# Patch and text embedding, scan-based token mixing, top-2 expert layer

A Trainium2 kernel in raw Bass, and a series of changes to it. Each change is traced through the code, then its result is given.

The kernel runs two rounds of two samples each: every round embeds patches and tokens, mixes them with scans on the vector engine, normalises the result into `nrm2` and picks two of eight experts per token. Pool scatters the rows of `nrm2` by indirect DMA into cleared slots of `slot_x`, 30 tiles of 128 rows per round. An expert phase then takes all 60 tiles through `xin`, two transposes, two matmul stages and `yo`, with separate buffers per parity and one PSUM bank per stage and parity, and stores the answers in `slot_y`. Pool gathers the answers back, and the vector engine adds them to `h` before the output DMAs. All order between engines and DMA queues comes from counting semaphores such as `scattered`, `zeros_in`, `xt_mm`, `yo_ready` and `y_out`.

## The inputs

The reference program's inputs, by name, type and shape:

~~~text
x: float32 [4, 3, 224, 224]
x_txt: int32 [4, 512]
L0_tok_W: float32 [192, 768]
L0_tok_b: float32 [192]
L0_txt_basin_coords: float32 [32000, 64]
L0_txt_proj_w: float32 [192, 64]
L0_txt_norm_w: float32 [192]
L0_attn_time_decay: float32 [192]
L0_attn_time_first: float32 [192]
L0_attn_time_mix_k: float32 [1, 1, 192]
L0_attn_time_mix_v: float32 [1, 1, 192]
L0_attn_time_mix_r: float32 [1, 1, 192]
L0_attn_Wk: float32 [192, 192]
L0_attn_Wv: float32 [192, 192]
L0_attn_Wr: float32 [192, 192]
L0_attn_Wo: float32 [192, 192]
L0_ffn_Wg: float32 [192, 8]
L0_ffn_W1: float32 [8, 192, 384]
L0_ffn_b1: float32 [8, 384]
L0_ffn_W2: float32 [8, 384, 192]
L0_ffn_b2: float32 [8, 192]
~~~

## The kernel

This version passes the check below. Parts that the changes do not touch are left out, as marked.

~~~python
import concourse.bass as bass
from concourse import mybir
from contextlib import ExitStack
B, CH, HW, PATCH = 4, 3, 224, 16
D, PD, BASIN, VOCAB = 192, CH * PATCH * PATCH, 64, 32000
NP_, NT = (HW // PATCH) ** 2, 512
T = NP_ + NT
E, H = 8, 384
DA, DB = 128, D - 128
PAIR = 2
ROUNDS = B // PAIR
KP, KH, MOVE = PD // 128, H // 128, T // 2
TILES = [(0, NP_ // 2), (NP_ // 2, NP_ // 2)] + [(NP_ + 128 * j, 128) for j in range(NT // 128)]
NTILE = len(TILES)
NIMG = NP_ // 2
K = 2
EXP_TILES = -(-PAIR * T // 128)
SLOT_TILES = (K * PAIR * T + E * 127) // 128
SLOTS = SLOT_TILES * ROUNDS * 128
EPS, LN_EPS, RMS_EPS, MAXNORM = 1e-15, 1e-5, 1e-8, 1.0 - 0.004
ZMAX = 1.0 - 1e-7
def build(nc, xp, tokw, tokb, ids, basin, projt, normw, chan, attwa, attwb,
          w1a, w1b, w2, b2, wga, wgb, out, slot_x, slot_y):
    fp32, i32, u32 = mybir.dt.float32, mybir.dt.int32, mybir.dt.uint32
    ALU, ACT, AX = mybir.AluOpType, mybir.ActivationFunctionType, mybir.AxisListType
    ctx = ExitStack()
    with ctx:
        def sb(name, shape, dt=fp32):
            return ctx.enter_context(nc.sbuf_tensor(name, shape, dt))
        def sem(name):
            return ctx.enter_context(nc.semaphore(name))
# ... lines 32 to 65 left out
        x3 = sb("x3", [128, 3, T + 1])
        xm = sb("xm", [128, 3, 3, T])
        zb = sb("zb", [128, 2, T])
        kvr = sb("kvr", [128, 3, 3, T])
        kvrf = kvr[:].rearrange("p m l t -> p (m l t)")
        NPX = KP * PAIR * NP_
        xsq, xp_s = (kvrf[:, n * NPX:(n + 1) * NPX].rearrange("p (k c) -> p k c", k=KP) for n in range(2))
        osc = sb("osc", [128, T + 1])
        psc = sb("psc", [128, T + 1])
        qsc = sb("qsc", [128, T + 1])
        dif = sb("dif", [128, 4, T])
        ex = sb("ex", [128, 4, T])
        exf = ex[:].rearrange("p s t -> p (s t)")
        emb = exf[:, 0:PAIR * 4 * D].rearrange("p (j d) -> p j d", d=D)
        rowt = exf[0:BASIN, PAIR * 4 * D:PAIR * 4 * (D + 128)].rearrange("p (j n) -> p j n", n=128)
        nrm = exf[:, 0:PAIR * NTILE * D].rearrange("p (n d) -> p n d", d=D)
        bv = sb("bv", [128, T])
        num = sb("num", [128, T])
        scr, scra = num[:, 0:D], num[:, D:2 * D]
        nu2 = sb("nu2", [128, T])
        den = sb("den", [128, T])
        ys = kvr[:, 0]
        na, nb, gatet = xm[:, 0, 0:PAIR, :], xm[0:DB, 1, 0:PAIR, :], xm[0:E, 2, 0:PAIR, :]
        sc = sb("sc", [128, PAIR * NTILE, E])
        m8 = sb("m8", [128, PAIR * NTILE, 8])
        i8 = sb("i8", [128, PAIR * NTILE, 8], u32)
# ... lines 92 to 99 left out
        thr = sb("thr", [128, EXP_TILES])
        siota = sb("siota", [1, SLOT_TILES])
        rmask = sb("rmask", [128, E, PAIR * NTILE])
        cnt = sb("cnt", [128, 4, E, PAIR * NTILE])
        per_e = sb("per_e", [128, 5, E])
        over = sb("over", [128, E, EXP_TILES])
        le = cnt[0:1].rearrange("p a e n -> p (a e n)")[:, 0:SLOT_TILES * E].rearrange("p (s e) -> p s e", e=E)
        emf = sb("emf", [1, SLOT_TILES])
        slot0 = sb("slot0", [128, 1])
        posf = sb("posf", [128, K, PAIR * NTILE])
        emap = sb("emap", [1, ROUNDS * SLOT_TILES], i32)
        pos = sb("pos", [128, K * PAIR * NTILE], u32)
        pos_all = sb("pos_all", [128, ROUNDS, K * PAIR * NTILE], u32)
        prob_all = sb("prob_all", [128, ROUNDS, K, PAIR * NTILE])
        posg = sb("posg", [128, ROUNDS, K * PAIR * NTILE], u32)
        diff = dif[:].rearrange("p s t -> p (s t)")
        def pair_of(start, width):
            return [diff[:, start + n * width:start + (n + 1) * width] for n in range(2)]
        xin, hid, xta, xtb, hidt, yo = (pair_of(a, w) for a, w in
                                        ((0, D), (384, H), (1152, 128), (1408, 128), (1664, H), (2432, D)))
        NYG = K * PAIR * NTILE
        yg = [f[:, 0:NYG * D].rearrange("p (n d) -> p n d", d=D)
              for f in (xm[:].rearrange("p m l t -> p (m l t)"), kvrf)]
        NZ = SLOT_TILES * ROUNDS // 4
        zeros = xm[:].rearrange("p m l t -> p (m l t)")[:, 0:NZ * D]
        bank = [ctx.enter_context(nc.psum_tensor(f"bank{n}", [128, 512], fp32)) for n in range(8)]
        ids_in, emb_w_in, att_w_in, ffn_w_in = sem("ids_in"), sem("emb_w_in"), sem("att_w_in"), sem("ffn_w_in")
# ... lines 127 to 141 left out
        gt_mm, gt_ready, bias_mm, bias_added = sem("gt_mm"), sem("gt_ready"), sem("bias_mm"), sem("bias_added")
        zeros_set, zeros_in, mask_ready, rank_mm = sem("zeros_set"), sem("zeros_in"), sem("mask_ready"), sem("rank_mm")
        pos_ready, scattered, emap_ready = sem("pos_ready"), sem("scattered"), sem("emap_ready")
        x_in = [sem("x_in0"), sem("x_in1")]
        y_out = [sem("y_out0"), sem("y_out1")]
        xt_mm, xt_ready, up_mm, hid_ready = sem("xt_mm"), sem("xt_ready"), sem("up_mm"), sem("hid_ready")
        ht_mm, ht_ready, down_mm, yo_ready = sem("ht_mm"), sem("ht_ready"), sem("down_mm"), sem("yo_ready")
        y_added = sem("y_added")
        posg_ready, gathered, h_final = sem("posg_ready"), [sem("gathered0"), sem("gathered1")], sem("h_final")
        IMG_T = [(b * NTILE + t, b * NP_ + t * NIMG) for b in range(PAIR) for t in range(2)]
        TXT_T = [b * NTILE + 2 + j for b in range(PAIR) for j in range(4)]
        ALL_T = [(b, t, *TILES[t]) for b in range(PAIR) for t in range(NTILE)]
        TRG = [(b, t0, t1, TILES[t0][0], sum(TILES[t][1] for t in range(t0, t1)))
               for b in range(PAIR) for t0, t1 in ((0, 4), (4, 6))]
        LN = 2
        NG = 2 * len(TRG)
        NKVR = 3 * 3 * 2
        NSLOT = ROUNDS * SLOT_TILES
        NALL = PAIR * NTILE
        VEC = 107
        block = ctx.enter_context(nc.Block())
        def hr(i, g, p):
            return h[0:p, bass.ds(i * NALL + g, 1), :].rearrange("p o d -> p (o d)")
        def cleared(n):
            return slot_x[n * NZ * 128:(n + 1) * NZ * 128, :].rearrange("(p j) d -> p (j d)", p=128)
        @block.sync
        def _(sp):
            sp.dma_start(ids_s[:], ids).then_inc(ids_in, 16)
            for dst, src in ((tokw_s, tokw), (tokb_s, tokb.partition_broadcast(128)),
                             (normw_s, normw.partition_broadcast(128)), (projt_s, projt)):
                sp.dma_start(dst[:], src).then_inc(emb_w_in, 16)
            for dst, src in ((chan_s, chan), (attwa_s, attwa), (attwb_s, attwb)):
                sp.dma_start(dst[:], src).then_inc(att_w_in, 16)
            for dst, src in ((w1a_s, w1a), (w1b_s, w1b), (w2_s, w2), (b2_s, b2), (wga_s, wga), (wgb_s, wgb)):
                sp.dma_start(dst[:], src).then_inc(ffn_w_in, 16)
            sp.wait_ge(zeros_set, 1)
            for n in range(3):
                sp.dma_start(cleared(n), zeros).then_inc(zeros_in, 16)
            def load(s, par):
                sp.dma_start(xin[par], slot_x[bass.ds(s * 128, 128), :]).then_inc(x_in[par], 16)
            def store(s, par):
                sp.wait_ge(yo_ready, s + 1)
                sp.dma_start(slot_y[bass.ds(s * 128, 128), :], yo[par]).then_inc(y_out[par], 16)
            sp.wait_ge(scattered, 16 + 16 * NYG)
            sp.wait_ge(ys_ready, ROUNDS * 3)
            load(0, 0)
            load(1, 1)
            with sp.Fori(0, SLOT_TILES // 2 - 1) as q:
                for par in range(2):
                    s = q * 2 + par
                    sp.wait_ge(xt_mm, s + 1)
                    load(s + 2, par)
                    store(s, par)
            sp.wait_ge(scattered, 16 + 16 * NYG * ROUNDS)
            with sp.Fori(SLOT_TILES // 2 - 1, NSLOT // 2 - 1) as q:
                for par in range(2):
                    s = q * 2 + par
                    sp.wait_ge(xt_mm, s + 1)
                    load(s + 2, par)
                    store(s, par)
            store(NSLOT - 2, 0)
            store(NSLOT - 1, 1)
            with sp.Fori(0, ROUNDS) as i:
                sp.wait_ge(h_final, i + 1)
                for b in range(PAIR):
                    for kind in (slice(0, 2), slice(2, NTILE)):
                        t0, p = TILES[kind][0]
                        n = len(TILES[kind])
                        dst = out[bass.ds(i * PAIR + b, 1), t0:t0 + n * p, :].rearrange("o (t p) d -> p (o t) d", p=p)
                        sp.dma_start(dst, h[0:p, bass.ds(i * NALL + b * NTILE + kind.start, n), :]).then_inc(out_done, 16)
            sp.wait_ge(out_done, 16 * 2 * PAIR * ROUNDS)
        @block.gpsimd
        def _(pool):
            nc.gpsimd.memset(ones[:], 1.0).then_inc(pool_c, 1)
            nc.gpsimd.memset(ident[:], 0.0).then_inc(pool_c, 1)
            nc.gpsimd.iota(eiota[:], [[1, E]], base=0, channel_multiplier=0,
                           allow_small_or_imprecise_dtypes=True).then_inc(pool_c, 1)
            pool.wait_ge(pool_c, 3)
            nc.gpsimd.affine_select(out=ident[:], in_=ident[:], compare_op=ALU.not_equal, fill=1.0, base=0,
                                    pattern=[[-1, 128]], channel_multiplier=1).then_inc(pool_c, 1)
            nc.gpsimd.memset(zeros, 0.0).then_inc(zeros_set, 1)
            pool.wait_ge(idc_ready, 1)
            for j in range(B * 4):
                nc.gpsimd.indirect_dma_start(
                    out=rows[:, j, :], out_offset=None, in_=basin,
                    in_offset=bass.IndirectOffsetOnAxis(ap=idc[:, j:j + 1], axis=0)).then_inc(rows_in, 16)
            pool.wait_ge(zeros_set, 1)
            pool.dma_start(cleared(3), zeros).then_inc(scattered, 16)
            nc.gpsimd.memset(all1[:], 1.0).then_inc(pool_c, 1)
            nc.gpsimd.memset(vmask[:], 1.0).then_inc(pool_c, 1)
            nc.gpsimd.iota(thr[:], [[128, EXP_TILES]], base=0, channel_multiplier=0,
                           allow_small_or_imprecise_dtypes=True).then_inc(pool_c, 1)
            nc.gpsimd.iota(siota[:], [[1, SLOT_TILES]], base=0, channel_multiplier=0,
                           allow_small_or_imprecise_dtypes=True).then_inc(pool_c, 1)
            pool.wait_ge(pool_c, 8)
            nc.gpsimd.affine_select(out=before[:], in_=all1[:], compare_op=ALU.is_gt, fill=0.0, base=0,
                                    pattern=[[1, 128]], channel_multiplier=-1).then_inc(pool_c, 1)
# ... lines 239 to 242 left out
            with pool.Fori(0, ROUNDS) as i:
                for l in range(3):
                    g = i * 3 + l
                    pool.wait_ge(dif_ready, g + 1)
                    nc.gpsimd.tensor_tensor(carryp[:, 0:1], ones[0:1, :], ones[0:1, :], op=ALU.mult)
                    for s in range(2):
                        nc.gpsimd.tensor_scalar(dif[:, 2 + s, :], dif[:, s, :], 3e38, 0.0, op0=ALU.min, op1=ALU.max)\
                            .then_inc(clip_ready, 1)
                    for s in range(2):
                        nc.gpsimd.tensor_scalar(dif[:, s, :], dif[:, s, :], 0.0, -3e38, op0=ALU.min, op1=ALU.max)\
                            .then_inc(clip_ready, 1)
                    pool.wait_ge(ex_ready, g * 4 + 4)
                    nc.gpsimd.tensor_tensor(nu2[:], ex[:, 3, :], kvr[:, 1, l, :], op=ALU.mult).then_inc(t2_ready, 1)
                pool.wait_ge(zeros_in, 16 * 3)
                pool.wait_ge(scattered, 16)
                pool.wait_ge(pos_ready, i + 1)
                nc.gpsimd.tensor_tensor(carryp[:, 1:2], ones[0:1, :], ones[0:1, :], op=ALU.mult)
                for n, (b, t, off, p) in enumerate(ALL_T):
                    for k in range(K):
                        c = k * NALL + n
                        nc.gpsimd.indirect_dma_start(
                            out=slot_x, out_offset=bass.IndirectOffsetOnAxis(ap=pos[0:p, c:c + 1], axis=0),
                            in_=nrm2[0:p, n, :], in_offset=None).then_inc(scattered, 16)
            for i in range(ROUNDS):
                pool.wait_ge(posg_ready, 1)
                for par in range(2):
                    pool.wait_ge(y_out[par], 16 * SLOT_TILES // 2 * (i + 1))
                for n, (b, t, off, p) in enumerate(ALL_T):
                    for k in range(K):
                        c = k * NALL + n
                        nc.gpsimd.indirect_dma_start(
                            out=yg[i][0:p, c, :], out_offset=None, in_=slot_y[0:(i + 1) * SLOT_TILES * 128, :],
                            in_offset=bass.IndirectOffsetOnAxis(ap=posg[0:p, i, c:c + 1], axis=0))\
                            .then_inc(gathered[i], 16)
        @block.scalar
        def _(act):
            with act.Fori(0, ROUNDS) as i:
                act.wait_ge(o_mm, i * NALL + 1)
                act.dma_start(xp_s[:], xp[:, :, bass.ds(i * PAIR * NP_, PAIR * NP_)]).then_inc(xp_in, 16)
                act.wait_ge(xp_in, 16 * i + 16)
                nc.scalar.activation(xsq, xp_s[:], ACT.Square).then_inc(xsq_ready, 1)
# ... lines 284 to 296 left out
                for q in range(4):
                    act.wait_ge(a_vec, i * 4 + 4)
                    if q:
                        act.wait_ge(img_S, i * 8 + 4 + q)
                    nc.scalar.activation(scra[0:NIMG, :], hr(i, IMG_T[q][0], NIMG), ACT.Square,
                                         accum_out=st[:, 20, q:q + 1]).then_inc(img_S, 1)
                act.wait_ge(img_S, i * 8 + 8)
# ... lines 304 to 316 left out
                def layer_norm(n, dst):
                    act.wait_ge(var_ready, i * LN + n + 1)
                    nc.scalar.activation(rstd[:], mv[:, :, 1], ACT.Sqrt, bias=eps_s[:, 0:1]).then_inc(std_ready, 1)
                    for g in range(NG):
                        act.wait_ge(tr_mm, (i * LN + n) * NG + g + 1)
                        b, _, _, c0, cn = TRG[g // 2]
                        src = bank[g][0:DA if g % 2 == 0 else DB, 0:cn]
                        nc.scalar.activation(dst(b, g % 2, c0, cn), src, ACT.Copy).then_inc(tr_done, 1)
# ... lines 325 to 337 left out
                for n in range(NKVR):
                    m, l, half = n // 6, n // 2 % 3, n % 2
                    act.wait_ge(kvr_mm, i * NKVR + n + 1)
                    nc.scalar.activation(kvr[:, m, l, half * MOVE:half * MOVE + MOVE], bank[n % 8][:, 0:MOVE],
                                         ACT.Exp if m == 2 else ACT.Copy,
                                         scale=-1.0 if m == 2 else 1.0).then_inc(kvr_ready, 1)
                for l in range(3):
                    g = i * 3 + l
                    for s, (src, sign) in enumerate(((2, -1.0), (3, -1.0), (0, 1.0), (1, 1.0))):
                        act.wait_ge(clip_ready, g * 4 + s + 1)
                        nc.scalar.activation(ex[:, EXI[s], :], dif[:, src, :], ACT.Exp, scale=sign).then_inc(ex_ready, 1)
                layer_norm(1, lambda b, part, c0, cn: (na if part == 0 else nb)[:, b, c0:c0 + cn])
                act.wait_ge(gap_ready, i + 1)
                nc.scalar.activation(pr[:, 1, :], pr[:, 0, :], ACT.Exp).then_inc(e2_ready, 1)
                for g in range(len(TRG)):
                    act.wait_ge(gt_mm, i * len(TRG) + g + 1)
                    b, _, _, c0, cn = TRG[g]
                    nc.scalar.activation(gatet[:, b, c0:c0 + cn], bank[g][0:E, 0:cn], ACT.Copy).then_inc(gt_ready, 1)
            def gelu(s, par, first=False):
                act.wait_ge(up_mm, s + 1)
                if not first:
                    act.wait_ge(ht_mm, s - 1)
                nc.scalar.activation(hid[par], bank[2 + par][:, 0:H], ACT.Gelu).then_inc(hid_ready, 1)
            def answer(s, par, first=False):
                act.wait_ge(down_mm, s + 1)
                if not first:
                    act.wait_ge(y_out[par], y_stored(s, par))
                nc.scalar.activation(yo[par], bank[6 + par][:, 0:D], ACT.Copy).then_inc(yo_ready, 1)
            def y_stored(s, par):
                return s * 8 - 8 * par
# ... lines 368 to 381 left out
        def _(pe):
            pe.wait_ge(pool_c, 4)
            pe.wait_ge(emb_w_in, 16 * 4)
            with pe.Fori(0, ROUNDS) as i:
# ... lines 386 to 411 left out
                def transposes(n):
                    for g in range(NG):
                        b, t0, t1, c0, _ = TRG[g // 2]
                        f0, fn = (0, DA) if g % 2 == 0 else (DA, DB)
                        for t in range(t0, t1):
                            if g % 2 == 0:
                                pe.wait_ge(nrm_ready, (i * LN + n) * NALL + b * NTILE + t + 1)
                            off, p = TILES[t]
                            last = nc.tensor.transpose(bank[g][0:fn, off - c0:off - c0 + p],
                                                       (nrm, nrm2)[n][0:p, b * NTILE + t, f0:f0 + fn], ident[0:p, 0:p])
                        last.then_inc(tr_mm, 1)
                transposes(0)
                pe.wait_ge(att_w_in, 16 * 3)
                for n in range(NKVR):
                    m, l, half = n // 6, n // 2 % 3, n % 2
                    pe.wait_ge(xm_ready, i * 9 + 3 * m + 3)
                    if n >= 8:
                        pe.wait_ge(kvr_ready, i * NKVR + n - 7)
                    cols = slice(half * MOVE, half * MOVE + MOVE)
                    outs = [(l, 0, DA, 0)] if l < 2 else [(b, DA, D, DB * b) for b in range(PAIR)]
# ... lines 432 to 437 left out
                for n, (b, t, off, p) in enumerate(ALL_T):
                    pe.wait_ge(ys_ready, i * 3 + 3)
                    if n >= 8:
                        pe.wait_ge(o_added, i * NALL + n - 7)
                    dst = bank[n % 8][0:p, 0:D]
                    nc.tensor.matmul(dst, ys[:, b, off:off + p], attwa_s[:, 3, :], start=True, stop=False)
# ... lines 444 to 459 left out
                for g in range(len(TRG)):
# ... lines 461 to 465 left out
                    last.then_inc(gt_mm, 1)
                pe.wait_ge(gt_ready, (i + 1) * len(TRG))
                for n, (b, t, off, p) in enumerate(ALL_T):
                    if n >= 3:
                        pe.wait_ge(bias_added, i * NALL + n - 2)
                    nc.tensor.matmul(bank[4 + n % 3][0:p, 0:D], gatet[:, b, off:off + p], b2_s[:],
                                     start=True, stop=True).then_inc(bias_mm, 1)
            def transpose_x(s, par, first=False):
                pe.wait_ge(x_in[par], s * 8 + 16 - 8 * par)
                if not first:
                    pe.wait_ge(xt_ready, s - 1)
                nc.tensor.transpose(bank[par][:, 0:128], xin[par][:, 0:DA], ident[:])
                nc.tensor.transpose(bank[par][0:DB, 128:256], xin[par][:, DA:D], ident[:]).then_inc(xt_mm, 1)
            def up(s, par, e, first=False):
                pe.wait_ge(xt_ready, s + 1)
                if not first:
                    pe.wait_ge(hid_ready, s - 1)
                dst = bank[2 + par][:, 0:H]
                nc.tensor.matmul(dst, xta[par], w1a_s[:, bass.ds(e, 1), :].rearrange("p o n -> p (o n)"),
                                 start=True, stop=False)
                nc.tensor.matmul(dst, xtb[par][0:DB + 1, :], w1b_s[:, bass.ds(e, 1), :].rearrange("p o n -> p (o n)"),
                                 start=False, stop=True).then_inc(up_mm, 1)
            def transpose_h(s, par, first=False):
                pe.wait_ge(hid_ready, s + 1)
                if not first:
                    pe.wait_ge(ht_ready, s - 1)
                for j in range(KH):
                    last = nc.tensor.transpose(bank[4 + par][:, 128 * j:128 * j + 128],
                                               hid[par][:, 128 * j:128 * j + 128], ident[:])
                last.then_inc(ht_mm, 1)
            def down(s, par, e, first=False):
                pe.wait_ge(ht_ready, s + 1)
                if not first:
                    pe.wait_ge(yo_ready, s - 1)
                for j in range(KH):
                    last = nc.tensor.matmul(bank[6 + par][:, 0:D], hidt[par][:, 128 * j:128 * j + 128],
                                            w2_s[:, bass.ds(e, 1), j, :].rearrange("p o n -> p (o n)"),
                                            start=(j == 0), stop=(j == KH - 1))
                last.then_inc(down_mm, 1)
            def expert(s):
                return pe.value_load(emap[0:1, bass.ds(s, 1)], min_val=0, max_val=E - 1)
            def slot_tile(s, par, first_down=False, first_x=False, first=False, next_x=True):
                up(s, par, expert(s), first=first)
                if next_x:
                    transpose_x(s + 1, 1 - par, first=first_x)
                down(s - 1, 1 - par, expert(s - 1), first=first_down)
                transpose_h(s, par, first=first)
            pe.wait_ge(emap_ready, ROUNDS)
            transpose_x(0, 0, first=True)
            up(0, 0, expert(0), first=True)
# ... lines 516 to 525 left out
        def _(dve):
            V = nc.vector
# ... lines 528 to 551 left out
            PRE = 3
            with dve.Fori(0, ROUNDS) as i:
                steps = [0]
                def link(ins, alone=False):
                    steps[0] += 1
                    ins.then_inc(vec, 1)
                    dve.wait_ge(vec, i * VEC + PRE + steps[0])
                    if alone:
                        V.memset(carry[:], 0.0)
# ... lines 561 to 571 left out
                def row(n):
                    return st[:, n, :]
# ... lines 574 to 615 left out
                for q in range(4):
                    g = IMG_T[q][0]
                    link(V.tensor_scalar(hr(i, g, NIMG), b_img, st[:, 16, q:q + 1], None, op0=ALU.mult))
                    last = V.scalar_tensor_tensor(hr(i, g, NIMG), mx[:, q, 0:D], st[:, 18, q:q + 1],
                                                  hr(i, g, NIMG), op0=ALU.mult, op1=ALU.add)
                last.then_inc(a_vec, 1)
                for g in range(4):
# ... lines 623 to 629 left out
                for q in range(4):
                    g = IMG_T[q][0]
                    V.tensor_scalar(hr(i, g, NIMG), hr(i, g, NIMG), st[:, 22, q:q + 1], None, op0=ALU.mult)
                dve.wait_ge(rms_ready, i + 1)
                link(V.reciprocal(rin[:], rin[:]))
                for j, g in enumerate(TXT_T):
                    last = V.scalar_tensor_tensor(hr(i, g, 128), emb[:, j, :], rin[:, j:j + 1], normw_s[:],
                                                  op0=ALU.mult, op1=ALU.mult)
                link(last, alone=True)
                def layer_norm(n):
                    for g, (b, t, off, p) in enumerate(ALL_T):
                        last = V.bn_stats(bn[0:p, g, :], hr(i, g, p))
                    link(last, alone=True)
                    for g, (b, t, off, p) in enumerate(ALL_T):
                        last = V.bn_aggr(mv[0:p, g, :], bn[0:p, g, :])
                    last.then_inc(var_ready, 1)
                    dve.wait_ge(std_ready, i * LN + n + 1)
                    link(V.reciprocal(rstd[:], rstd[:]))
                    for g, (b, t, off, p) in enumerate(ALL_T):
                        V.tensor_scalar((nrm, nrm2)[n][0:p, g, :], hr(i, g, p), mv[0:p, g, 0:1], rstd[0:p, g:g + 1],
                                        op0=ALU.subtract, op1=ALU.mult).then_inc(nrm_ready, 1)
                layer_norm(0)
                dve.wait_ge(scattered, 16)
                dve.wait_ge(zeros_in, 16 * 3)
                dve.wait_ge(tr_done, (i * LN + 1) * NG)
                for m in range(3):
                    for l in range(3):
                        n = m * 3 + l
                        dve.wait_ge(z_ready, i * 9 + n + 1)
                        V.scalar_tensor_tensor(xm[:, m, l, :], x3[:, l, 1:T + 1], chan_s[:, 2 + m, l // 2:l // 2 + 1],
                                               zb[:, n % 2, :], op0=ALU.mult, op1=ALU.add).then_inc(xm_ready, 1)
                for l in range(3):
                    g = i * 3 + l
                    k, v, er = (kvr[:, m, l, :] for m in range(3))
                    w, u = chan_s[:, 0, l // 2:l // 2 + 1], chan_s[:, 1, l // 2:l // 2 + 1]
                    dve.wait_ge(kvr_ready, i * NKVR + 2 * l + 2)
                    link(V.tensor_tensor_scan(osc[:, 1:T + 1], w.to_broadcast([128, T]), k, -1e38,
                                              op0=ALU.add, op1=ALU.max))
                    V.scalar_tensor_tensor(dif[:, 0, :], osc[:, 0:T], w, k, op0=ALU.add, op1=ALU.subtract)
                    V.scalar_tensor_tensor(dif[:, 1, :], k, u, osc[:, 0:T], op0=ALU.add, op1=ALU.subtract)\
                        .then_inc(dif_ready, 1)
                    dve.wait_ge(kvr_ready, i * NKVR + 6 + 2 * l + 2)
                    dve.wait_ge(ex_ready, g * 4 + 1)
                    link(V.tensor_tensor(bv[:], ex[:, 0, :], v, op=ALU.mult))
                    dve.wait_ge(ex_ready, g * 4 + 3)
                    V.tensor_tensor_scan(psc[:, 1:T + 1], ex[:, 2, :], bv[:], 0.0, op0=ALU.mult, op1=ALU.add)
                    link(V.tensor_tensor_scan(qsc[:, 1:T + 1], ex[:, 2, :], ex[:, 0, :], 0.0, op0=ALU.mult, op1=ALU.add))
                    V.tensor_tensor(num[:], ex[:, 1, :], psc[:, 0:T], op=ALU.mult)
                    link(V.tensor_tensor(den[:], ex[:, 1, :], qsc[:, 0:T], op=ALU.mult))
                    dve.wait_ge(ex_ready, g * 4 + 4)
                    link(V.tensor_tensor(den[:], den[:], ex[:, 3, :], op=ALU.add))
                    dve.wait_ge(kvr_ready, i * NKVR + 12 + 2 * l + 2)
                    link(V.scalar_tensor_tensor(den[:], er, 1.0, den[:], op0=ALU.add, op1=ALU.mult))
                    dve.wait_ge(t2_ready, g + 1)
                    link(V.tensor_tensor(num[:], num[:], nu2[:], op=ALU.add))
                    link(V.reciprocal(den[:], den[:]))
                    V.tensor_tensor(ys[:, l, :], num[:], den[:], op=ALU.mult).then_inc(ys_ready, 1)
                for n, (b, t, off, p) in enumerate(ALL_T):
                    dve.wait_ge(o_mm, i * NALL + n + 2)
                    V.tensor_tensor(hr(i, n, p), bank[n % 8][0:p, 0:D], hr(i, n, p), op=ALU.add).then_inc(o_added, 1)
                dve.wait_ge(o_added, (i + 1) * NALL)
                dve.wait_ge(scattered, i * 16 * NYG + 16)
                V.memset(carry[:], 0.0)
                layer_norm(1)
                dve.wait_ge(gate_mm, i + 1)
                for b in range(PAIR):
                    for p, t0, t1 in ((NIMG, 0, 2), (128, 2, NTILE)):
                        n0, n1 = b * NTILE + t0, b * NTILE + t1
                        last = V.tensor_copy(sc[0:p, n0:n1, :], bank[7][0:p, E * n0:E * n1].rearrange(
                            "p (n e) -> p n e", e=E))
                link(last, alone=True)
                for n in range(NALL):
                    last = V.max(m8[:, n, :], sc[:, n, :])
                link(last, alone=True)
                for n in range(NALL):
                    last = V.max_index(i8[:, n, :], m8[:, n, :], sc[:, n, :])
                V.tensor_tensor(pr[:, 0, :], m8[:, :, 1], m8[:, :, 0], op=ALU.subtract).then_inc(gap_ready, 1)
                link(last)
                link(V.tensor_copy(ixf[:], i8[:, :, 0:2]))
                both = [128, E, NALL]
                for s in range(K):
                    link(V.tensor_tensor(oh[:, s], ixf[:, :, s].rearrange("p (o n) -> p o n", o=1).to_broadcast(both),
# ... lines 712 to 720 left out
                    .then_inc(gate_ready, 1)
                link(V.tensor_tensor(rmask[:], oh[:, 0], oh[:, 1], op=ALU.add))
                V.tensor_tensor(rmask[:], rmask[:], vmask[:].rearrange("p (o n) -> p o n", o=1).to_broadcast(both),
                                op=ALU.mult).then_inc(mask_ready, 1)
                V.tensor_copy(prob_all[:, bass.ds(i, 1)].rearrange("p o k n -> p (o k) n"), pr[:, 2:4, :])
                dve.wait_ge(rank_mm, i + 1)
                def flat(ap):
                    return ap.rearrange("p e n -> p (e n)")
                total, sums, slot, prod = (cnt[:, n] for n in range(4))
                link(V.tensor_copy(flat(total), bank[7][:, E * NALL:2 * E * NALL]))
                link(V.tensor_tensor_scan(flat(sums), ones[:].to_broadcast([128, E * NALL]), flat(total), 0.0,
                                          op0=ALU.mult, op1=ALU.add))
                link(V.tensor_tensor(sums, sums, total, op=ALU.subtract))
                link(V.tensor_reduce(per_e[:, 0, :], total, axis=AX.X, op=ALU.add))
                over_s = [128, E, EXP_TILES]
                link(V.tensor_tensor(over[:], per_e[:, 0, :].rearrange("p (e o) -> p e o", o=1).to_broadcast(over_s),
                                     thr[:].rearrange("p (o j) -> p o j", o=1).to_broadcast(over_s), op=ALU.is_gt))
                link(V.tensor_reduce(per_e[:, 1, :], over[:], axis=AX.X, op=ALU.add))
                link(V.tensor_tensor_scan(per_e[:, 2, :], ones[:].to_broadcast([128, E]), per_e[:, 1, :], 0.0,
                                          op0=ALU.mult, op1=ALU.add))
                link(V.tensor_tensor(per_e[:, 3, :], per_e[:, 2, :], per_e[:, 1, :], op=ALU.subtract))
                link(V.scalar_tensor_tensor(per_e[:, 4, :], per_e[:, 3, :], 128.0, sums[:, :, 0],
                                            op0=ALU.mult, op1=ALU.subtract))
                link(V.tensor_scalar(per_e[:, 4, :], per_e[:, 4, :], slot0[:], None, op0=ALU.add))
                link(V.tensor_tensor(flat(slot), flat(sums), bank[7][:, 0:E * NALL], op=ALU.add))
                link(V.tensor_tensor(slot, slot, per_e[:, 4, :].rearrange("p (e o) -> p e o", o=1).to_broadcast(both),
                                     op=ALU.add))
                for k in range(K):
                    link(V.tensor_tensor(prod, slot, oh[:, k], op=ALU.mult))
                    link(V.tensor_reduce(posf[:, k, :], prod.rearrange("p e n -> p n e"), axis=AX.X, op=ALU.add))
                V.tensor_copy(pos[:], posf[:].rearrange("p k n -> p (k n)")).then_inc(pos_ready, 1)
                V.tensor_copy(pos_all[:, bass.ds(i, 1)].rearrange("p o c -> p (o c)"), posf[:].rearrange("p k n -> p (k n)"))
                le_s = [1, SLOT_TILES, E]
                link(V.tensor_tensor(le, per_e[0:1, 2, :].rearrange("p (o e) -> p o e", o=1).to_broadcast(le_s),
                                     siota[:].rearrange("p (s o) -> p s o", o=1).to_broadcast(le_s), op=ALU.is_le))
                link(V.tensor_reduce(emf[:], le, axis=AX.X, op=ALU.add))
                V.tensor_scalar_min(emap[:, bass.ds(i * SLOT_TILES, SLOT_TILES)], emf[:], float(E - 1))\
                    .then_inc(emap_ready, 1)
                link(V.tensor_scalar_add(slot0[:], slot0[:], float(SLOT_TILES * 128)))
                for n, (b, t, off, p) in enumerate(ALL_T):
                    dve.wait_ge(bias_mm, i * NALL + n + 1)
                    V.tensor_tensor(hr(i, n, p), bank[4 + n % 3][0:p, 0:D], hr(i, n, p), op=ALU.add)\
                        .then_inc(bias_added, 1)
                dve.wait_ge(bias_added, (i + 1) * NALL)
                assert steps[0] == VEC, steps[0]
            V.memset(xtb[0][DB:DB + 1, :], 1.0)
            V.memset(xtb[1][DB:DB + 1, :], 1.0)
            V.tensor_copy(posg[:], pos_all[:]).then_inc(posg_ready, 1)
            def x_out(s, par, first=False):
                dve.wait_ge(xt_mm, s + 1)
                if not first:
                    dve.wait_ge(up_mm, s - 1)
                V.tensor_copy(xta[par], bank[par][:, 0:128])
                V.tensor_copy(xtb[par][0:DB, :], bank[par][0:DB, 128:256]).then_inc(xt_ready, 1)
            def h_out(s, par, first=False):
                dve.wait_ge(ht_mm, s + 1)
                if not first:
                    dve.wait_ge(down_mm, s - 1)
                V.tensor_copy(hidt[par], bank[4 + par][:, 0:H]).then_inc(ht_ready, 1)
# ... lines 780 to 783 left out
            h_out(1, 1, first=True)
            with dve.Fori(1, NSLOT // 2 - 1) as q:
                x_out(q * 2 + 1, 1)
                h_out(q * 2, 0)
                x_out(q * 2 + 2, 0)
                h_out(q * 2 + 1, 1)
            x_out(NSLOT - 1, 1)
            h_out(NSLOT - 2, 0)
            h_out(NSLOT - 1, 1)
            for i in range(ROUNDS):
                dve.wait_ge(gathered[i], 16 * NYG)
                for k in range(K):
                    if k:
                        dve.wait_ge(y_added, i * K * NALL + NALL)
                    for n, (b, t, off, p) in enumerate(ALL_T):
                        g = i * NALL + n
                        V.scalar_tensor_tensor(h[0:p, g, :], yg[i][0:p, k * NALL + n, :], prob_all[0:p, i, k, n:n + 1],
                                               h[0:p, g, :], op0=ALU.mult, op1=ALU.add).then_inc(y_added, 1)
                dve.wait_ge(y_added, (i + 1) * K * NALL)
                V.memset(carry[:], 0.0).then_inc(h_final, 1)
EXI = (0, 1, 2, 3)
_INS = [("xp", (128, KP, B * NP_)), ("tokw", (128, KP, D)), ("tokb", (D,)), ("ids", (128, B * 4)),
# ... lines 806 to 808 left out
def kernel(x, x_txt, L0_tok_W, L0_tok_b, L0_txt_basin_coords, L0_txt_proj_w, L0_txt_norm_w,
# ... lines 810 to 838 left out
    for name, shape in _INS:
# ... lines 840 to 842 left out
        args.append(nc.dram_tensor(name, a.shape, mybir.dt.from_np(a.dtype), kind="ExternalInput").ap())
    args.append(nc.dram_tensor("out", (B, T, D), mybir.dt.float32, kind="ExternalOutput").ap())
    for name in ("slot_x", "slot_y"):
        args.append(nc.dram_tensor(name, (SLOTS, D), mybir.dt.float32, kind="Internal").ap())
# ... lines 847 to 850 left out
~~~

## The check

Each version is built for the chip and then run in the instruction-level simulator with its race detector on. The run must end, and the outputs must be finite and agree with the reference within bounds. A version can fail by a data race (a PSUM bank conflict among them), a semaphore race, a deadlock, NaN or inf, wrong values, a read of memory that it has not written, or a refusal by the build. The simulator fills memory that was never written with NaN and refuses most reads of bytes that still belong to an earlier tile.

## Change 1, to the kernel above

~~~diff
--- before.py
+++ after.py
@@ -162,8 +162,6 @@
         block = ctx.enter_context(nc.Block())
         def hr(i, g, p):
             return h[0:p, bass.ds(i * NALL + g, 1), :].rearrange("p o d -> p (o d)")
-        def cleared(n):
-            return slot_x[n * NZ * 128:(n + 1) * NZ * 128, :].rearrange("(p j) d -> p (j d)", p=128)
         @block.sync
         def _(sp):
             sp.dma_start(ids_s[:], ids).then_inc(ids_in, 16)
@@ -175,14 +173,15 @@
             for dst, src in ((w1a_s, w1a), (w1b_s, w1b), (w2_s, w2), (b2_s, b2), (wga_s, wga), (wgb_s, wgb)):
                 sp.dma_start(dst[:], src).then_inc(ffn_w_in, 16)
             sp.wait_ge(zeros_set, 1)
-            for n in range(3):
-                sp.dma_start(cleared(n), zeros).then_inc(zeros_in, 16)
+            for n in range(4):
+                sp.dma_start(slot_x[n * NZ * 128:(n + 1) * NZ * 128, :].rearrange("(p j) d -> p (j d)", p=128),
+                             zeros).then_inc(zeros_in, 16)
             def load(s, par):
                 sp.dma_start(xin[par], slot_x[bass.ds(s * 128, 128), :]).then_inc(x_in[par], 16)
             def store(s, par):
                 sp.wait_ge(yo_ready, s + 1)
                 sp.dma_start(slot_y[bass.ds(s * 128, 128), :], yo[par]).then_inc(y_out[par], 16)
-            sp.wait_ge(scattered, 16 + 16 * NYG)
+            sp.wait_ge(scattered, 16 * NYG)
             sp.wait_ge(ys_ready, ROUNDS * 3)
             load(0, 0)
             load(1, 1)
@@ -192,7 +191,7 @@
                     sp.wait_ge(xt_mm, s + 1)
                     load(s + 2, par)
                     store(s, par)
-            sp.wait_ge(scattered, 16 + 16 * NYG * ROUNDS)
+            sp.wait_ge(scattered, 16 * NYG * ROUNDS)
             with sp.Fori(SLOT_TILES // 2 - 1, NSLOT // 2 - 1) as q:
                 for par in range(2):
                     s = q * 2 + par
@@ -225,8 +224,6 @@
                 nc.gpsimd.indirect_dma_start(
                     out=rows[:, j, :], out_offset=None, in_=basin,
                     in_offset=bass.IndirectOffsetOnAxis(ap=idc[:, j:j + 1], axis=0)).then_inc(rows_in, 16)
-            pool.wait_ge(zeros_set, 1)
-            pool.dma_start(cleared(3), zeros).then_inc(scattered, 16)
             nc.gpsimd.memset(all1[:], 1.0).then_inc(pool_c, 1)
             nc.gpsimd.memset(vmask[:], 1.0).then_inc(pool_c, 1)
             nc.gpsimd.iota(thr[:], [[128, EXP_TILES]], base=0, channel_multiplier=0,
@@ -253,8 +250,7 @@
                             .then_inc(clip_ready, 1)
                     pool.wait_ge(ex_ready, g * 4 + 4)
                     nc.gpsimd.tensor_tensor(nu2[:], ex[:, 3, :], kvr[:, 1, l, :], op=ALU.mult).then_inc(t2_ready, 1)
-                pool.wait_ge(zeros_in, 16 * 3)
-                pool.wait_ge(scattered, 16)
+                pool.wait_ge(zeros_in, 16 * 4)
                 pool.wait_ge(pos_ready, i + 1)
                 nc.gpsimd.tensor_tensor(carryp[:, 1:2], ones[0:1, :], ones[0:1, :], op=ALU.mult)
                 for n, (b, t, off, p) in enumerate(ALL_T):
@@ -271,7 +267,7 @@
                     for k in range(K):
                         c = k * NALL + n
                         nc.gpsimd.indirect_dma_start(
-                            out=yg[i][0:p, c, :], out_offset=None, in_=slot_y[0:(i + 1) * SLOT_TILES * 128, :],
+                            out=yg[i][0:p, c, :], out_offset=None, in_=slot_y,
                             in_offset=bass.IndirectOffsetOnAxis(ap=posg[0:p, i, c:c + 1], axis=0))\
                             .then_inc(gathered[i], 16)
         @block.scalar
@@ -649,8 +645,7 @@
                         V.tensor_scalar((nrm, nrm2)[n][0:p, g, :], hr(i, g, p), mv[0:p, g, 0:1], rstd[0:p, g:g + 1],
                                         op0=ALU.subtract, op1=ALU.mult).then_inc(nrm_ready, 1)
                 layer_norm(0)
-                dve.wait_ge(scattered, 16)
-                dve.wait_ge(zeros_in, 16 * 3)
+                dve.wait_ge(zeros_in, 16 * 4)
                 dve.wait_ge(tr_done, (i * LN + 1) * NG)
                 for m in range(3):
                     for l in range(3):
@@ -688,7 +683,6 @@
                     dve.wait_ge(o_mm, i * NALL + n + 2)
                     V.tensor_tensor(hr(i, n, p), bank[n % 8][0:p, 0:D], hr(i, n, p), op=ALU.add).then_inc(o_added, 1)
                 dve.wait_ge(o_added, (i + 1) * NALL)
-                dve.wait_ge(scattered, i * 16 * NYG + 16)
                 V.memset(carry[:], 0.0)
                 layer_norm(1)
                 dve.wait_ge(gate_mm, i + 1)
~~~

The change moves the fourth clear of `slot_x` to the sync queue under `zeros_in`, lowers the `scattered` counts, drops the vector engine's `scattered` waits, and gathers from all of `slot_y`. Two things are to be checked: whether the previous round's scatters have read `nrm2` before `layer_norm(1)` rewrites it, and whether all `slot_y` rows in a gather's source are stored before it.

In round 0 Pool issues `NYG` = 24 scatters, each reading `nrm2[0:p, n, :]` and posting 16 on `scattered` at completion. In round 1 `layer_norm(1)` writes `(nrm, nrm2)[n][0:p, g, :]` with n = 1, the same buffer. The diff deletes both vector waits on `scattered`, so the vector engine has awaited a count of 0. What still links it to Pool is what Pool posts in round 1, `t2_ready` and, through the scalar engine, `clip_ready`, after the scatters in Pool's program. That shows only that they were issued, since Pool awaits no `scattered` count either. The Trainium skill's DMA page lets only the full completion increment show that a DMA is done. A scatter still reading `nrm2` can therefore send round 1's values to round 0's slots.

The gather source is the second thing to check. `y_out[par]` at 240 covers 15 stores per parity, 30 tiles or 3,840 rows, while `in_=slot_y` declares all 7,680; nothing orders the stores of tiles 30 to 59 before round 0's gather, but the positions that round 0's gathers name are all below 3,840. That leaves the overwrite of `nrm2` inside round 1.

Verdict: it fails with a data race.

Result: the version failed with a data race.

~~~text
RaceCondition: Single-core race (core 0)
WRITE(nrm2) without proper synchronization with prior op READ(nrm2) that updates scattered to 16, but this WRITE only waited on scattered >= 0. The prior op is SDMA packets on SWDGE queue 0 (qPoolDynamic) engines 0,1,2,3,4,5,6,7,8,9,10,11,12,13 (#16 on engine 0).
Prior Instruction I-364 :  PL DMACopy out=[dt.float32@slot_x_set:[[192, 7680], [1, 192]]] in=[dt.float32@nrm2_set:[[2304, 98], [1, 192]], dt.uint32@pos_set:[[24, 98], [1, 1]], R[Pool_last_index_362]] queue=qPoolDynamic mode=Copy oob_is_err=True cce_op=AluOpType.bypass single_packet=False ant_dge_precooked=False  update:S[scattered]+=16
[cut]
~~~

## Change 2, to the kernel above

~~~diff
--- before.py
+++ after.py
@@ -175,8 +175,9 @@
             for dst, src in ((w1a_s, w1a), (w1b_s, w1b), (w2_s, w2), (b2_s, b2), (wga_s, wga), (wgb_s, wgb)):
                 sp.dma_start(dst[:], src).then_inc(ffn_w_in, 16)
             sp.wait_ge(zeros_set, 1)
-            for n in range(3):
-                sp.dma_start(cleared(n), zeros).then_inc(zeros_in, 16)
+            for n in range(4):
+                sp.dma_start(slot_x[n * NZ * 128:(n + 1) * NZ * 128, :].rearrange("(p j) d -> p (j d)", p=128),
+                             zeros).then_inc(zeros_in, 16)
             def load(s, par):
                 sp.dma_start(xin[par], slot_x[bass.ds(s * 128, 128), :]).then_inc(x_in[par], 16)
             def store(s, par):
@@ -271,7 +272,7 @@
                     for k in range(K):
                         c = k * NALL + n
                         nc.gpsimd.indirect_dma_start(
-                            out=yg[i][0:p, c, :], out_offset=None, in_=slot_y[0:(i + 1) * SLOT_TILES * 128, :],
+                            out=yg[i][0:p, c, :], out_offset=None, in_=slot_y,
                             in_offset=bass.IndirectOffsetOnAxis(ap=posg[0:p, i, c:c + 1], axis=0))\
                             .then_inc(gathered[i], 16)
         @block.scalar
~~~

The change makes the sync queue clear four blocks of `slot_x` instead of three, keeps the Pool queue's `cleared(3)`, and gathers from all of `slot_y`. Two things are to be checked: whether the waits on `zeros_in` and `scattered` order all the clears with each other and before the scatters, and whether every `slot_y` row in a gather's source is stored before that gather.

`NZ` is 30 * 2 // 4 = 15, so each clear covers 1,920 rows of `slot_x` and block 3 is rows 5760 to 7679. The sync queue's loop now reaches n = 3 and clears that block, posting `zeros_in`. Pool still issues `pool.dma_start(cleared(3), zeros)` on the same rows, posting `scattered`. Each queue waits for `zeros_set` before its clear, and neither awaits the other's semaphore there. The Trainium skill's DMA page gives no order across queues without an awaited completion, so two writes of one block are unordered.

Both write zeros, so that pair alone leaves the same bytes on a chip. The count is worse: four clears post 64 on `zeros_in`, while Pool and the vector engine await `16 * 3` = 48. One clear can still be running when scatters land or `xm`, which holds `zeros`, is rewritten.

At the gather, round 0 awaits 240 per parity, 30 stores or 3,840 rows, and `in_=slot_y` declares 7,680, but the positions that round 0's gathers name are all below 3,840. The waits for 48 stand later in program order than the two clears of block 3, which conflict first.

Verdict: it fails with a data race.

Result: the version failed with a data race.

~~~text
RaceCondition: Single-core race (core 0)
WRITE(slot_x) without proper synchronization with prior op WRITE(slot_x) that updates scattered to 16, but this WRITE only waited on scattered >= 0. Both are SDMA packets (numbered per (queue, engine) ring, over the whole run, in the order their producers registered them): prior is packets on SWDGE queue 0 (qPoolDynamic) engines 0,1,2,3,4,5,6,7,8,9,10,11,12,13,14,15 (#16 on engine 0); current is packets on HWDGE queue of SP (qSPDynamicHW) engines 0,1,2,3,4,5,6,7,8,9,10,11,12,13,14,15 (#17 on engine 0): different DMA queues, and nothing but a waited semaphore orders packets across queues. Remed [cut]
[cut]
~~~

## Change 3, to the kernel above

~~~diff
--- before.py
+++ after.py
@@ -182,7 +182,7 @@
             def store(s, par):
                 sp.wait_ge(yo_ready, s + 1)
                 sp.dma_start(slot_y[bass.ds(s * 128, 128), :], yo[par]).then_inc(y_out[par], 16)
-            sp.wait_ge(scattered, 16 + 16 * NYG)
+            sp.wait_ge(scattered, 16 * NYG)
             sp.wait_ge(ys_ready, ROUNDS * 3)
             load(0, 0)
             load(1, 1)
@@ -192,7 +192,7 @@
                     sp.wait_ge(xt_mm, s + 1)
                     load(s + 2, par)
                     store(s, par)
-            sp.wait_ge(scattered, 16 + 16 * NYG * ROUNDS)
+            sp.wait_ge(scattered, 16 * NYG * ROUNDS)
             with sp.Fori(SLOT_TILES // 2 - 1, NSLOT // 2 - 1) as q:
                 for par in range(2):
                     s = q * 2 + par
~~~

The change lowers by 16 the two `scattered` counts that the sync queue awaits before loading `slot_x` rows. Two things are to be checked: whether `scattered` at `16 * NYG` means that every first-round scatter has landed before `load(0, 0)`, and whether `16 * NYG * ROUNDS` means that every scatter has landed before the second loop's loads.

Pool's `cleared(3)` posts 16 on `scattered`, and `pool.wait_ge(scattered, 16)` holds every scatter until that clear has landed. `NYG` is 2 * 12 = 24, so the scatters of round 0 carry the count from 16 to 400. The sync queue now awaits 384, of which the clear supplies 16; the other 368 are what any 23 of the 24 scatters give. `sp.wait_ge(ys_ready, ROUNDS * 3)` does not close the gap, because the vector engine posts the sixth `ys_ready` in round 1 before its own `dve.wait_ge(scattered, i * 16 * NYG + 16)`. `load(0, 0)` then reads rows 0 to 127 of `slot_x` while a scatter that can own some of them is still outstanding.

The second wait has the same shortfall. All 49 DMAs post 784, and `16 * NYG * ROUNDS` is 768. Round 0 is complete by then, since the vector engine awaits 400 before round 1's `pos_ready`, so 368 of round 1's 384 suffice. The loop's first trip, s = 28, loads tile 30, the first of round 1's rows. In the sync queue's program the wait for 384 comes first.

Verdict: it fails with a semaphore race.

Result: the version failed with a semaphore race.

~~~text
SemaphoreRace: SP (I-71) waits for semaphore $154 scattered >= 384, which can be met by Pool (I-300) (incremented it to 16), Pool (I-366) (incremented it to 32), Pool (I-369) (incremented it to 48), Pool (I-372) (incremented it to 64), Pool (I-375) (incremented it to 80), Pool (I-378) (incremented it to 96), Pool (I-381) (incremented it to 112), Pool (I-384) (incremented it to 128), Pool (I-387) (incremented it to 144), Pool (I-390) (incremented it to 160), Pool (I-393) (incremented it to 176), Pool (I-396) (incremented it to 192), Pool (I-399) (incremented it to 208), Pool (I-402) (incremented it to 224), Pool (I-405) (incremented it to 240), Pool (I-408) (incremented it to 256), Pool (I-411) (incremented it to 272), Pool (I-414) (incremented it to 288), Pool (I-417) (incremented it to 304), Pool (I-420) (incremented it to 320), Pool (I-423) (incremented it to 336), Pool (I-426) (incremented it to 352), Pool (I-429) (incremented it to 368), Pool (I-432) (incremented it to 384) and also by Pool (I-300) (incremented it to 16), Pool (I-369) (incremented it to 48), Pool (I-372) (incremented it to 64), Pool (I-375) (incremented it to 80), Pool (I-378) (incremented it to 96), Pool (I-381) (incremented it to 112), Pool (I-384) (incremented it to 128), Pool (I-387) (incremented it to 14 [cut]
~~~

## Change 4, to the kernel above

~~~diff
--- before.py
+++ after.py
@@ -186,21 +186,21 @@
             sp.wait_ge(ys_ready, ROUNDS * 3)
             load(0, 0)
             load(1, 1)
-            with sp.Fori(0, SLOT_TILES // 2 - 1) as q:
-                for par in range(2):
-                    s = q * 2 + par
-                    sp.wait_ge(xt_mm, s + 1)
-                    load(s + 2, par)
-                    store(s, par)
+            for s in range(2):
+                sp.wait_ge(xt_mm, s + 1)
+                load(s + 2, s)
+            def rows_and_answers(lo, hi):
+                with sp.Fori(lo // 2, hi // 2) as q:
+                    for par in range(2):
+                        s = q * 2 + par
+                        sp.wait_ge(xt_mm, s - 1)
+                        load(s, par)
+                        store(s - 4, par)
+            rows_and_answers(4, SLOT_TILES)
             sp.wait_ge(scattered, 16 + 16 * NYG * ROUNDS)
-            with sp.Fori(SLOT_TILES // 2 - 1, NSLOT // 2 - 1) as q:
-                for par in range(2):
-                    s = q * 2 + par
-                    sp.wait_ge(xt_mm, s + 1)
-                    load(s + 2, par)
-                    store(s, par)
-            store(NSLOT - 2, 0)
-            store(NSLOT - 1, 1)
+            rows_and_answers(SLOT_TILES, NSLOT)
+            for s in range(NSLOT - 4, NSLOT):
+                store(s, s % 2)
             with sp.Fori(0, ROUNDS) as i:
                 sp.wait_ge(h_final, i + 1)
                 for b in range(PAIR):
~~~

The change issues the first four loads ahead of the loops and pairs each later `load(s, par)` with `store(s - 4, par)` in `rows_and_answers`, leaving four stores for the end. Two things are to be checked: whether `xt_mm` at `s - 1` means that `xin[par]` is free for `load(s, par)`, and whether the later stores still let `answer`, which waits on `y_out[par]`, and all engines advance.

Tile s - 2 is the previous occupant of `xin[par]`, and `transpose_x(s - 2)` is its reader, raising `xt_mm` to s - 1. `load(s, par)` waits for exactly that count, and the two loads of tiles 2 and 3 wait for 1 and 2. Loads 0 to 29 stand before `sp.wait_ge(scattered, 16 + 16 * NYG * ROUNDS)` and 30 to 59 behind it, so each tile's rows are scattered before it is loaded.

The stores run 0 to 25, 26 to 55 and 56 to 59, all 60 once and in order. `answer` for tile s awaits 16 * (s // 2) on `y_out[par]`, which is the store of s - 2, now issued behind `load(s + 2, par)` where that tile exists and behind all loads otherwise. That load needs `xt_mm` at s + 1. `answer` also awaits `down_mm` at s + 1, and `slot_tile` puts `down(s)` after the transposes of tiles through s + 2, so the load was already allowed.

`store(s - 4, par)` needs the answer of s - 4, whose `down` follows `transpose_x(s - 2)`; loads through s are already issued. Each wait points to earlier work, so every engine advances.

Verdict: it passes the check.

Result: the version passed the check.
